# A change to a kernel

A Trainium2 kernel in raw Bass. Each change is traced through the code before it is run; then its result is given, and at the end why.

## The inputs

The reference program's inputs, by name, type and shape:

~~~text
x: float32 [12500, 32]
src: int32 [200000]
dst: int32 [200000]
edge_attr_16: float32 [200000, 16]
edge_attr_32: float32 [200000, 32]
L0_gnn_w: float32 [4, 32, 32]
L0_gnn_fc_w: float32 [1, 64]
L0_gnn_fc_b: float32 [1]
L0_gnn_bias: float32 [32]
L1_gnn_W1: float32 [32, 16]
L1_gnn_b1: float32 [16]
L1_gnn_W2: float32 [16, 32]
L1_gnn_b2: float32 [32]
L1_gnn_W3: float32 [32, 16]
L1_gnn_b3: float32 [16]
L1_gnn_W4: float32 [16, 32]
L1_gnn_b4: float32 [32]
L2_gnn_W1: float32 [80, 56]
L2_gnn_b1: float32 [56]
L2_gnn_W2: float32 [56, 32]
L2_gnn_b2: float32 [32]
L3_gnn_g: float32 [1, 32]
~~~

## The kernel

This version passes the check below. Parts that the changes do not touch are left out, as marked.

~~~python
import concourse.bass as bass
from concourse import mybir
from contextlib import ExitStack
f32 = mybir.dt.float32
bf16 = mybir.dt.bfloat16
i32 = mybir.dt.int32
ALU = mybir.AluOpType
ACT = mybir.ActivationFunctionType
AX = mybir.AxisListType
P = 128
N, E, F, HEADS, HID = 12500, 200000, 32, 4, 16
ATTR, MID = 16, 56
NJ = 100
NP_REAL = N // NJ
T = 1600
EP_REAL = E // T
N_PAD, E_PAD = P * NJ, P * T
TB = 32
NIT = T // (2 * TB)
CH = 8
STEPS = TB // CH
BIG = 3.4e38
MAGIC = 12582912.0
W_DS = 2 + ATTR + F
W_XA = HEADS + F
W_SS = 1 + W_XA + F
W_V = HEADS * F + HEADS + F
SPLITS = ((0, 112), (112, 125))
def hold(eng, sem, value, tick):
    eng.wait_ge(sem, value)
    eng.sem_inc(tick, 1)
class Build:
    def __init__(self, nc, a, out):
        self.nc, self.a, self.out, self.n, self.owned = nc, a, out, 0, {}
    def sb(self, ctx, name, shape, dt=f32):
        self.n += 1
        return ctx.enter_context(self.nc.sbuf_tensor(f"{name}_{self.n}", shape, dt))
    def ps(self, ctx, name, shape, dt=f32):
        self.n += 1
        return ctx.enter_context(self.nc.psum_tensor(f"{name}_{self.n}", shape, dt))
    def sem(self, ctx, name):
        self.n += 1
        s = self.nc.alloc_semaphore(f"{name}_{self.n}")
        if id(ctx) not in self.owned:
            self.owned[id(ctx)] = []
            ctx.callback(self.release, id(ctx))
        self.owned[id(ctx)].append(s)
        return s
    def release(self, key):
        self.nc.clear_and_free_semaphores(self.owned.pop(key))
        self.nc.all_engine_barrier()
    def dram(self, name, shape, dt=f32):
        return self.nc.dram_tensor(name, shape, dt, kind="Internal").ap()
    def setup(self, ctx):
        nc, a = self.nc, self.a
        sb = lambda name, shape, dt=f32: self.sb(ctx, name, shape, dt)
        self.irow = sb("irow", [P, P])
        self.ipart = sb("ipart", [P, 1])
        self.inode = sb("inode", [P, NJ])
        self.irow_b = sb("irow_b", [P, P], bf16)
        self.ident = sb("ident", [P, P])
        self.ident_b = sb("ident_b", [P, P], bf16)
        self.tri = sb("tri", [P, P])
# ... lines 64 to 71 stand in the diff
        self.s_v = self.dram("s_v", (E_PAD + 1, W_V))
        self.s_m = self.dram("s_m", (E_PAD + 1, HEADS))
        self.s_1 = self.dram("s_1", (E_PAD + 1, HID))
        self.s_1b = self.dram("s_1b", (E_PAD + 1, HID))
# ... lines 76 to 82 stand in the diff
                nc.gpsimd.iota(self.irow[:], [[1, P]], base=0, channel_multiplier=0,
                               allow_small_or_imprecise_dtypes=True)
                nc.gpsimd.iota(self.ipart[:], [[1, 1]], base=0, channel_multiplier=1,
                               allow_small_or_imprecise_dtypes=True)
                nc.gpsimd.iota(self.inode[:], [[1, NJ]], base=0, channel_multiplier=NJ,
                               allow_small_or_imprecise_dtypes=True)
                pool.drain().then_inc(s_io, 1)
            @block.vector
            def _(v):
# ... lines 92 to 96 left out
                v.drain().then_inc(s_ms, 1)
                v.wait_ge(s_io, 1)
# ... lines 99 to 103 left out
                v.wait_ge(s_in, 16 * 6)
                nc.vector.tensor_copy(self.edge[:, 0:T, :], ki[:])
            @block.sync
            def _(sp):
                sp.wait_ge(s_ms, 1)
                for lo, hi in SPLITS:
                    sp.dma_start(self.x[lo:hi], a["x"].rearrange("(p j) f -> p j f", j=NJ)[lo:hi]).then_inc(s_in, 16)
                    with nc.allow_non_contiguous_dma(reason="keys interleaved"):
                        for k, name in ((0, "dst"), (1, "src")):
                            sp.dma_start(ki[lo:hi, :, k], a[name].rearrange("(p t) -> p t", t=T)[lo:hi]).then_inc(s_in, 16)
                n = 0
# ... lines 115 to 174 stand in the diff
                    nc.vector.tensor_tensor(cnt[:], cnt[:], H[:, k, :], ALU.add)
                v.drain()
                nc.vector.tensor_tensor_scan(incl[:], self.ones[:, 0:NJ], cnt[:], 0.0, ALU.mult, ALU.add)
                v.drain().then_inc(s_rs, 1)
                v.wait_ge(s_pre, 1)
                nc.vector.tensor_tensor(start[:], incl[:], cnt[:], ALU.subtract)
# ... lines 181 to 188 left out
                nc.vector.tensor_scalar(t1[:], self.inode[:], float(E_PAD), None, ALU.add)
                nc.vector.scalar_tensor_tensor(t2[:], start[:], -1.0 - E_PAD, cnt[:], ALU.add, ALU.add)
                v.drain()
                nc.vector.tensor_tensor(start[:], start[:], t1[:], ALU.subtract)
                nc.vector.tensor_tensor(t2[:], t2[:], full[:], ALU.mult)
                v.drain()
                nc.vector.tensor_tensor(start[:], start[:], full[:], ALU.mult)
# ... lines 196 to 224 stand in the diff
            pT = self.ps(c, "pT", [P, CH, P], bf16)
# ... lines 226 to 233 stand in the diff
            s_pay = self.sem(c, "s_pay")
            extra = prepare(c)
            nload = loads(None, None, None, None, extra)
            block = c.enter_context(nc.Block())
            NS = 2 * STEPS
            target = rows
            @block.vector
            def _(v):
                def onehots(s, buf):
                    for k in range(CH):
                        t = s * CH + k
                        nc.vector.tensor_scalar(ohp[:, buf, k, :], self.irow_b[:], kb[:, 0, t:t + 1], None, ALU.is_equal)
# ... lines 246 to 288 stand in the diff
                    for k in range(CH):
                        mm = nc.tensor.transpose(pT[:, k, :], ohp[:, buf, k, :], self.ident_b[:])
# ... lines 291 to 319 stand in the diff
                    for s in range(NS):
                        h = s // STEPS
                        if s % STEPS == 0:
                            hold(pool, s_pay, i * 2 + h + 1, tick)
                        hold(pool, s_pos, i * NS + s + 1, tick)
# ... lines 325 to 328 left out
                for h in range(2):
                    pool.wait_ge(s_sc[h], NIT * TB * 16)
            @block.sync
            def _(sp):
                sp.wait_ge(s_prep, 1)
                for h in range(2):
                    loads(sp, 0, h, (pay, s_ld[h]), extra)
                with sp.Fori(0, NIT - 1) as i:
                    for h in range(2):
                        hold(sp, s_sc[h], (i + 1) * (TB * 16), tick)
# ... lines 339 to 349 stand in the diff
                    at = bass.ds((i * 2 + h) * TB, TB)
                    for lo, hi in SPLITS:
                        sp.dma_start(pay[lo:hi, h, :, 2:2 + ATTR], a16[lo:hi, at, :]).then_inc(done, 16)
                        sp.dma_start(pay[lo:hi, h, :, 2 + ATTR:W_DS], a32[lo:hi, at, :]).then_inc(done, 16)
# ... lines 354 to 360 stand in the diff
            "contm": self.sb(ctx, "contm", [P, T]),
            "fix": self.sb(ctx, "fix", [P, 1], i32),
            "w": self.sb(ctx, "w", [P, P]),
            "wm": self.sb(ctx, "wm", [P, P]),
        }
    def order(self, ctx, key, o=None):
        nc = self.nc
        o = o or self.order_tiles(ctx)
        with ExitStack() as c:
            prev = self.sb(c, "prev", [P, 1])
            last = self.sb(c, "lastk", [P, 1])
# ... lines 372 to 375 left out
            s_a, s_b, s_w, s_m = (self.sem(c, n_) for n_ in ("s_a", "s_b", "s_w", "s_m"))
            block = c.enter_context(nc.Block())
            @block.sync
            def _(sp):
                sp.wait_ge(s_a, 1)
                sp.dma_start(prev[1:P, :], last[0:P - 1, :]).then_inc(s_b, 16)
                sp.wait_ge(s_b, 16)
            @block.tensor
            def _(pe):
                pe.wait_ge(s_w, 1)
                nc.tensor.matmul(pw[:], wb[:], self.ident[:], start=True, stop=True).then_inc(s_m, 1)
            @block.vector
            def _(v):
                nc.vector.memset(prev[:], -1.0)
                nc.vector.tensor_copy(last[:], key[:, T - 1:T])
                v.drain().then_inc(s_a, 1)
# ... lines 392 to 394 left out
                v.wait_ge(s_b, 16)
# ... lines 396 to 413 left out
                v.wait_ge(s_m, 1)
# ... lines 415 to 420 left out
    def join(self, o, tail, W, s, is_max):
# ... lines 422 to 425 left out
        with ExitStack() as c:
# ... lines 427 to 432 left out
            s_t, s_s, s_b, s_g, s_r, s_o, s_d = (self.sem(c, n) for n in ("s_t", "s_s", "s_b", "s_g", "s_r", "s_o", "s_d"))
            block = c.enter_context(nc.Block())
            @block.tensor
            def _(pe):
                for k, (lo, hi) in enumerate(groups):
                    if k:
                        pe.wait_ge(s_d, k)
                    nc.tensor.transpose(pt[0:hi - lo, :], tail[:, lo:hi], self.ident[:]).then_inc(s_t, 1)
                    pe.wait_ge(s_s, k + 1)
                    nc.tensor.transpose(pb[:, 0:hi - lo], sT[0:hi - lo, 0:P], self.ident[0:hi - lo, 0:hi - lo]).then_inc(s_b, 1)
            @block.vector
            def _(v):
                nc.vector.memset(sT[:], neutral)
                v.drain()
                for k, (lo, hi) in enumerate(groups):
# ... lines 448 to 453 left out
                    v.wait_ge(s_b, k + 1)
# ... lines 455 to 460 left out
            def _(pool):
                nc.gpsimd.indirect_dma_start(row[:], None, s[:, :], bass.IndirectOffsetOnAxis(o["fix"][:, 0:1], 0)).then_inc(s_g, 16)
                pool.wait_ge(s_r, 1)
                nc.gpsimd.indirect_dma_start(s[:, :], bass.IndirectOffsetOnAxis(o["fix"][:, 0:1], 0), row[:], None).then_inc(s_o, 16)
                pool.wait_ge(s_o, 16)
    def fetch(self, s, idx, out):
        nc = self.nc
        with ExitStack() as c:
            s_g = self.sem(c, "s_g")
            block = c.enter_context(nc.Block())
            @block.gpsimd
            def _(pool):
                for j in range(NJ):
                    nc.gpsimd.indirect_dma_start(out[:, j, :], None, s[:, :], bass.IndirectOffsetOnAxis(idx[:, j:j + 1], 0)).then_inc(s_g, 16)
                pool.wait_ge(s_g, 16 * NJ)
    def spread(self, z, idx, rows, table=None):
        nc = self.nc
        with ExitStack() as c:
            s_g, s_t = self.sem(c, "s_g"), self.sem(c, "s_t")
# ... lines 480 to 485 stand in the diff
                    pool.wait_ge(s_g, 16 * NJ)
            @block.sync
            def _(sp):
                if table is not None:
                    sp.dma_start(table.rearrange("(p j) f -> p j f", j=NJ), rows[:]).then_inc(s_t, 16)
                    sp.wait_ge(s_t, 16)
    def first_rows(self, table, idx, out):
        nc = self.nc
        with ExitStack() as c:
            s_g = self.sem(c, "s_g")
            block = c.enter_context(nc.Block())
            @block.gpsimd
            def _(pool):
                nc.gpsimd.indirect_dma_start(out[:], None, table[:, :], bass.IndirectOffsetOnAxis(idx, 0)).then_inc(s_g, 16)
                pool.wait_ge(s_g, 16)
    def dense(self, src, J, K, M, weights, post):
        nc = self.nc
        G = NJ // J
        with ExitStack() as c:
# ... lines 505 to 507 left out
            s_t, s_c, s_m, s_p = (self.sem(c, n) for n in ("s_t", "s_c", "s_m", "s_p"))
            block = c.enter_context(nc.Block())
            @block.tensor
            def _(pe):
                for g in range(G + 1):
# ... lines 513 to 517 left out
                    if g >= 1:
# ... lines 519 to 521 left out
                        nc.tensor.matmul(po[(g - 1) % 2][:], xT[0:J * K, (g - 1) % 2, :], weights, start=True, stop=True).then_inc(s_m, 1)
            @block.scalar
            def _(act):
                for g in range(G):
                    act.wait_ge(s_t, g + 1)
                    if g >= 2:
                        act.wait_ge(s_m, g - 1)
                    nc.scalar.copy(xT[0:J * K, g % 2, :], pt[g % 2][0:J * K, :]).then_inc(s_c, 1)
            @block.vector
            def _(v):
                for g in range(G):
                    v.wait_ge(s_m, g + 1)
                    post(v, g, po[g % 2])
                    v.drain().then_inc(s_p, 1)
    def block_diagonal(self, ctx, w, K, M, J=4, transform=None):
        nc = self.nc
        wd = self.sb(ctx, "wd", [P, J * M])
        with ExitStack() as c:
            s_z, s_l = self.sem(c, "s_z"), self.sem(c, "s_l")
            block = c.enter_context(nc.Block())
            @block.vector
            def _(v):
                nc.vector.memset(wd[:], 0.0)
                v.drain().then_inc(s_z, 1)
            @block.sync
            def _(sp):
                sp.wait_ge(s_z, 1)
                for j in range(J):
                    sp.dma_start(wd[j * K:(j + 1) * K, j * M:(j + 1) * M], w).then_inc(s_l, 16)
                sp.wait_ge(s_l, 16 * J)
        return wd[0:J * K, :]
    def row_of(self, ctx, b, n, J=1):
        nc = self.nc
        t = self.sb(ctx, "bias", [P, J, n])
        with ExitStack() as c:
            s_l = self.sem(c, "s_l")
            block = c.enter_context(nc.Block())
            @block.sync
            def _(sp):
                for j in range(J):
                    sp.dma_start(t[:, j, :], b.rearrange("(o n) -> o n", o=1).to_broadcast([P, n])).then_inc(s_l, 16)
                sp.wait_ge(s_l, 16 * J)
        return t
    def norm(self, y):
        nc = self.nc
        with ExitStack() as c:
            m, q = self.sb(c, "m", [P, NJ]), self.sb(c, "q", [P, NJ])
            sq = self.sb(c, "sq", [P, NJ, F])
            s_v, s_q = self.sem(c, "s_v"), self.sem(c, "s_q")
# ... lines 571 to 591 left out
            def _(act):
                act.wait_ge(s_v, 1)
                nc.scalar.activation(q[:], q[:], ACT.Sqrt).then_inc(s_q, 1)
    def dst_order(self, ctx):
# ... lines 596 to 598 left out
        with ExitStack() as c:
            s_l = self.sem(c, "s_l")
            block = c.enter_context(nc.Block())
            @block.sync
            def _(sp):
                with nc.allow_non_contiguous_dma(reason="key columns of the sorted rows"):
                    sp.dma_start(self.edge[:, 0:T, :], self.ds.rearrange("(p t) w -> p t w", t=T)[:, :, 0:2]).then_inc(s_l, 16)
                sp.wait_ge(s_l, 16)
            @block.vector
            def _(v):
                v.wait_ge(s_l, 16)
                nc.vector.tensor_copy(self.src_i[:], self.edge[:, 0:T, 1])
                nc.vector.tensor_copy(self.key0_i[:], self.edge[:, 0:1, 0])
        return self.order(ctx, self.edge[:, 0:T, 0])
    def attention(self, d, first_d):
# ... lines 614 to 620 stand in the diff
                xa = self.sb(c, "xa", [P, NJ, W_XA])
                w_s = self.sb(c, "w_s", [F, HEADS, F])
                fc = self.sb(c, "fc", [F, 2 * F])
                fcb = self.sb(c, "fcb", [P, 1])
                pr = self.sb(c, "pr", [F, 2, HEADS, F])
                u = self.sb(c, "u", [F, 2 * HEADS])
                ud = self.sb(c, "ud", [P, 4 * 2 * HEADS])
                with ExitStack() as cc:
                    s_l, s_u, s_d = (self.sem(cc, n) for n in ("s_l", "s_u", "s_d"))
                    block = cc.enter_context(nc.Block())
                    @block.sync
                    def _(sp):
                        sp.dma_start(w_s[:], a["L0_gnn_w"].rearrange("h f o -> f h o")).then_inc(s_l, 16)
                        sp.dma_start(fc[:], a["L0_gnn_fc_w"].to_broadcast([F, 2 * F])).then_inc(s_l, 16)
                        sp.dma_start(fcb[:], a["L0_gnn_fc_b"].rearrange("(o n) -> o n", o=1).to_broadcast([P, 1])).then_inc(s_l, 16)
# ... lines 636 to 656 left out
            dsv = self.ds.rearrange("(p t) w -> p t w", t=T)
            def prepare(c):
# ... lines 659 to 663 left out
            def loads(sp, i, h, to, extra):
                if sp is not None:
# ... lines 666 to 668 left out
                    sp.dma_start(pay[:, h, :, 1 + W_XA:W_SS], dsv[:, at, 2 + ATTR:W_DS]).then_inc(done, 16)
                return 2
            def fill(v, i, h, pay, extra):
                zt, carry, cb = extra
                at = bass.ds((i * 2 + h) * TB, TB)
                nc.vector.tensor_copy(cb[:], d["cont"][:, at])
                nc.vector.tensor_copy(pay[:, h, :, 0], self.edge[:, at, 1])
                v.drain()
                for f in range(W_XA):
# ... lines 678 to 684 stand in the diff
            s = self.order_tiles(o_ctx)
            with ExitStack() as c:
                ka = self.sb(c, "ka", [P, T, 1 + HEADS])
                s_l = self.sem(c, "s_l")
                with ExitStack() as cc:
                    block = cc.enter_context(nc.Block())
                    @block.sync
                    def _(sp):
                        sp.dma_start(ka[:], ssv[:, :, 0:1 + HEADS]).then_inc(s_l, 16)
                        sp.wait_ge(s_l, 16)
                    @block.vector
                    def _(v):
                        v.wait_ge(s_l, 16)
                        nc.vector.tensor_copy(key0[:], ka[:, 0:1, 0])
                self.order(None, ka[:, :, 0], s)
                with ExitStack() as cc:
                    s_v, s_o = self.sem(cc, "s_v"), self.sem(cc, "s_o")
                    block = cc.enter_context(nc.Block())
                    @block.vector
                    def _(v):
                        for k in range(HEADS):
                            nc.vector.tensor_tensor_scan(ka[:, :, 1 + k], s["contm"][:], ka[:, :, 1 + k], -BIG, ALU.min, ALU.max)
                        v.drain().then_inc(s_v, 1)
                    @block.sync
                    def _(sp):
                        sp.wait_ge(s_v, 1)
                        sp.dma_start(self.s_m[0:E_PAD].rearrange("(p t) w -> p t w", t=T), ka[:, :, 1:1 + HEADS]).then_inc(s_o, 16)
                        sp.wait_ge(s_o, 16)
# ... lines 713 to 720 left out
                    def _(v):
                        nc.vector.tensor_tensor(mx[:], mx[:], ab[:, :, 0:HEADS], ALU.add)
                        v.drain()
                        nc.vector.scalar_tensor_tensor(ab[:, :, HEADS:], mx[:], 0.2, mx[:], ALU.mult, ALU.max)
# ... lines 725 to 732 left out
    def attention_edges(self, s, tail, key0, e_d, ssv):
# ... lines 734 to 736 left out
        with ExitStack() as c:
# ... lines 738 to 740 left out
            V = self.sb(c, "V", [P, 2, TB, W_V])
# ... lines 742 to 745 left out
            s_ld = [self.sem(c, "s_ld") for _ in range(2)]
            s_st = [self.sem(c, "s_st") for _ in range(2)]
            s_e, s_p, s_r, s_v, tick = (self.sem(c, n) for n in ("s_e", "s_p", "s_r", "s_v", "tick"))
# ... lines 749 to 779 left out
            def _(act):
                with act.Fori(0, NIT) as i:
                    for h in range(2):
                        hold(act, s_e, i * 2 + h + 1, tick)
                        nc.scalar.activation(p[:, h], e[:, h], ACT.Exp).then_inc(s_p, 1)
# ... lines 785 to 817 left out
                def _(sp):
                    sp.dma_start(w[:], a["L0_gnn_w"].rearrange("h f o -> (h f) o")).then_inc(s_l, 16)
# ... lines 820 to 841 left out
    def gather_sum(self, d, y_d, s_dram, tail):
        nc = self.nc
        sv = s_dram[0:E_PAD].rearrange("(p t) w -> p t w", t=T)
        with ExitStack() as c:
            buf = self.sb(c, "buf", [P, 2, TB, HID])
# ... lines 847 to 854 left out
            def _(act):
                with act.Fori(0, NIT) as i:
                    for h in range(2):
                        hold(act, s_free[h], i + 1, tick)
                        nc.scalar.copy(idx[:, h, :], self.src_i[:, bass.ds((i * 2 + h) * TB, TB)]).then_inc(s_i, 1)
            @block.gpsimd
            def _(pool):
                with pool.Fori(0, NIT) as i:
                    for h in range(2):
                        hold(pool, s_i, i * 2 + h + 1, tick)
                        for t in range(TB):
                            nc.gpsimd.indirect_dma_start(buf[:, h, t, :], None, y_d[:, :],
                                                         bass.IndirectOffsetOnAxis(idx[:, h, t:t + 1], 0)).then_inc(s_g[h], 16)
# ... lines 868 to 915 left out
                    def _(v):
                        nc.vector.tensor_tensor(h[:], h[:], y[:], ALU.add)
                        v.drain()
                        nc.vector.tensor_tensor(h[:], h[:], b_in[:].to_broadcast([P, NJ, HID]), ALU.add)
                        v.drain()
                        nc.vector.tensor_scalar(h[:], h[:], 0.0, None, ALU.max)
# ... lines 922 to 935 left out
    def edge_mlp(self, d, first_d, last_d):
        nc, a = self.nc, self.a
        D = 2 * F + ATTR
        with ExitStack() as top:
# ... lines 940 to 943 left out
            dsv = self.ds.rearrange("(p t) w -> p t w", t=T)
            sv = self.s_2[0:E_PAD].rearrange("(p t) w -> p t w", t=T)
            with ExitStack() as c:
# ... lines 947 to 951 left out
                V = self.sb(c, "V", [P, 2, TB, F])
# ... lines 953 to 957 left out
                pT = [self.ps(c, "pT", [D, 4 * P]) for _ in range(2)]
# ... lines 959 to 961 left out
                with ExitStack() as cc:
                    s_m, s_l = self.sem(cc, "s_m"), self.sem(cc, "s_l")
                    block = cc.enter_context(nc.Block())
                    @block.vector
                    def _(v):
                        nc.vector.memset(w1[:], 0.0)
                        nc.vector.memset(b1[:], 1.0)
                        nc.vector.memset(tail[:], -BIG)
                        v.drain().then_inc(s_m, 1)
# ... lines 971 to 983 left out
                s_i, s_f, s_T, s_c, s_1, s_h, s_2, s_y, s_v, s_free, s_z, tick = (self.sem(c, n) for n in names)
# ... lines 985 to 1010 left out
                def _(pool):
                    with pool.Fori(0, NIT) as i:
                        for h in range(2):
                            hold(pool, s_i, i * 2 + h + 1, tick)
                            for t in range(TB):
                                nc.gpsimd.indirect_dma_start(et[:, h, t, 0:F], None, x_d[:, :],
                                                             bass.IndirectOffsetOnAxis(idx[:, h, t:t + 1], 0)).then_inc(s_g[h], 16)
                @block.vector
                def _(v):
# ... lines 1020 to 1028 left out
                    with v.Fori(0, NIT) as i:
# ... lines 1030 to 1036 left out
                        for h in range(2):
                            for q in range(NQ):
                                hold(v, s_z, (i * 2 + h) * NQ + q + 1, tick)
                                nc.vector.scalar_tensor_tensor(hT[:, q % 2, :], zT[:, q % 2, :], 0.01, zT[:, q % 2, :],
                                                               ALU.mult, ALU.max).then_inc(s_h, 1)
# ... lines 1042 to 1050 left out
                def _(pe):
                    with pe.Fori(0, NIT) as i:
                        for h in range(2):
                            hold(pe, s_g[h], (i + 1) * (16 * TB), tick)
                            hold(pe, s_f, i * 2 + h + 1, tick)
                            for q in range(NQ + 2):
                                n = (i * 2 + h) * NQ
                                if q < NQ:
                                    for k in range(4):
                                        mm = nc.tensor.transpose(pT[q % 2][:, k * P:(k + 1) * P], et[:, h, 4 * q + k, :], self.ident[:])
                                    mm.then_inc(s_T, 1)
# ... lines 1062 to 1064 left out
                                if q >= 2:
# ... lines 1066 to 1068 left out
                                    for k in range(4):
                                        mm = nc.tensor.matmul(p2[:, 4 * (q - 2) + k, :], hT[:, (q - 2) % 2, k * P:(k + 1) * P], w2[:],
                                                              start=True, stop=True)
                            mm.then_inc(s_2, 1)
                            hold(pe, s_y, i * 2 + h + 1, tick)
                @block.scalar
                def _(act):
                    with act.Fori(0, NIT) as i:
                        for h in range(2):
                            n = (i * 2 + h) * NQ
                            for q in range(NQ + 1):
                                if q < NQ:
                                    hold(act, s_T, n + q + 1, tick)
                                    nc.scalar.copy(eT[:, q % 2, :], pT[q % 2][:]).then_inc(s_c, 1)
                                if q >= 1:
                                    hold(act, s_1, n + q, tick)
                                    nc.scalar.activation(zT[:, (q - 1) % 2, :], p1[(q - 1) % 2][:], ACT.Identity,
                                                         bias=b1[0:MID + 1, 0:1]).then_inc(s_z, 1)
                            hold(act, s_2, i * 2 + h + 1, tick)
                            for k in range(2):
                                o = slice(k * TB // 2, (k + 1) * TB // 2)
                                last = nc.scalar.copy(V[:, h, o, :], p2[:, o, :])
                            last.then_inc(s_y, 1)
# ... lines 1092 to 1098 left out
                    def _(v):
                        nc.vector.tensor_tensor(y[:], y[:], self.x[:], ALU.max)
                        v.drain()
                        nc.vector.tensor_tensor(y[:], y[:], self.x[:], ALU.add)
                self.norm(y)
    def finish(self):
        nc = self.nc
        with ExitStack() as c:
# ... lines 1107 to 1110 left out
                def _(v):
                    nc.vector.tensor_tensor(y[:], self.x[:], self.edge_sum[:], ALU.add)
            self.norm(y)
            s_o = self.sem(c, "s_o")
            block = c.enter_context(nc.Block())
            @block.sync
            def _(sp):
                for lo, hi in SPLITS:
                    sp.dma_start(self.out.rearrange("(p j) f -> p j f", j=NJ)[lo:hi], self.x[lo:hi]).then_inc(s_o, 16)
# ... lines 1120 to 1125 stand in the diff
            self.sort_by_dst(first_d, last_d)
            d = self.dst_order(top)
            self.attention(d, first_d)
            self.gin(d, last_d)
            self.edge_mlp(d, first_d, last_d)
            self.finish()
_INS = ["x", "src", "dst", "edge_attr_16", "edge_attr_32", "L0_gnn_w", "L0_gnn_fc_w", "L0_gnn_fc_b", "L0_gnn_bias",
# ... lines 1133 to 1148 left out
~~~

## The check

Each version is built for the chip and then run in the instruction-level simulator with its race detector on. The run must end, and the outputs must be finite and agree with the reference within bounds. A version can fail by a data race, a semaphore race, a deadlock, NaN or inf, wrong values, a read of memory that it has not written, or a refusal by the build. The simulator fills memory that was never written with NaN and refuses most reads of bytes that still belong to an earlier tile.

## Change 1, to the kernel above

~~~diff
--- before.py
+++ after.py
@@ -64,8 +64,8 @@
         self.tri_b = sb("tri_b", [P, P], bf16)
         self.ones = sb("ones", [P, P])
         self.x = sb("x", [P, NJ, F])
-        self.zero = sb("zero", [P, 1600])
-        self.edge = sb("edge", [P, T + CH, 2])
+        self.zero = sb("zero", [P, T // 2])
+        self.edge = sb("edge", [P, T + 2 * CH, 2])
         self.z_x = self.dram("z_x", (E_PAD + N_PAD, W_XA))
         self.z_e = self.dram("z_e", (E_PAD + N_PAD, 2 * HEADS))
         self.z_2 = self.dram("z_2", (E_PAD + N_PAD, F))
@@ -76,7 +76,8 @@
         self.s_2 = self.dram("s_2", (E_PAD + 1, F))
         with ExitStack() as c:
             ki = self.sb(c, "ki", [P, T, 2], i32)
-            s_in, s_z, s_io, s_ms = (self.sem(c, n) for n in ("s_in", "s_z", "s_io", "s_ms"))
+            s_in, s_io, s_ms = (self.sem(c, n) for n in ("s_in", "s_io", "s_ms"))
+            self.s_z = self.sem(ctx, "s_z")
             block = c.enter_context(nc.Block())
             @block.gpsimd
             def _(pool):
@@ -115,60 +116,57 @@
                 for z in (self.z_x, self.z_e, self.z_2):
                     w = z.shape[1]
                     rows = z[0:E_PAD].rearrange("(p t) w -> p (t w)", p=P)
-                    for k in range(w):
-                        sp.dma_start(rows[:, k * T:(k + 1) * T], self.zero[:]).then_inc(s_z, 16)
+                    for k in range(2 * w):
+                        sp.dma_start(rows[:, k * T // 2:(k + 1) * T // 2], self.zero[:]).then_inc(self.s_z, 16)
                         n += 1
                 for s in (self.s_v, self.s_m, self.s_1, self.s_1b, self.s_2):
-                    sp.dma_start(s[E_PAD:E_PAD + 1, :], self.zero[0:1, 0:s.shape[1]]).then_inc(s_z, 16)
+                    sp.dma_start(s[E_PAD:E_PAD + 1, :], self.zero[0:1, 0:s.shape[1]]).then_inc(self.s_z, 16)
                     n += 1
-                sp.wait_ge(s_z, 16 * n)
-                sp.wait_ge(s_in, 16 * 6)
-    def csr(self, ctx, which, first=None, last=None):
-        nc = self.nc
-        kp = self.sb(ctx, "kp", [P, T + CH])
-        kj = self.sb(ctx, "kj", [P, T + CH])
-        C = self.sb(ctx, "C", [P, CH, NJ])
-        first = first or self.sb(ctx, "first", [P, NJ], i32)
-        last = last or self.sb(ctx, "last", [P, NJ], i32)
+                self.zeroed = 16 * n
+    def csr(self, ctx, digits, which, C, first, last):
+        nc = self.nc
+        kp, kj = digits
         with ExitStack() as c:
             H = self.sb(c, "H", [P, CH, NJ])
             cnt, incl, start, full, t1, t2 = (self.sb(c, n, [P, NJ]) for n in ("cnt", "incl", "start", "full", "t1", "t2"))
-            kb = self.sb(c, "kb", [P, 2, 2 * TB])
+            kbp = self.sb(c, "kbp", [P, 2 * TB])
+            kbj = self.sb(c, "kbj", [P, 2 * TB])
             ohp = self.sb(c, "ohp", [P, 2, CH, P], bf16)
             ohj = self.sb(c, "ohj", [P, 2, CH, P], bf16)
             Hp = self.ps(c, "Hp", [P, 2, CH, P])
             pre = self.ps(c, "pre", [P, 1])
-            s_oh, s_h, s_rs, s_pre, tick = (self.sem(c, n) for n in ("s_oh", "s_h", "s_rs", "s_pre", "tick"))
+            names = ("s_dig", "s_kp", "s_oj", "s_op", "s_mm", "s_add", "s_rs", "s_pre", "tick")
+            s_dig, s_kp, s_oj, s_op, s_mm, s_add, s_rs, s_pre, tick = (self.sem(c, n) for n in names)
             block = c.enter_context(nc.Block())
             NS = 2 * STEPS
+            GS = NS // 2
             @block.vector
             def _(v):
                 key = self.edge[:, :, which]
                 nc.vector.memset(H[:], 0.0)
+                nc.vector.memset(Hp[:, 1], 0.0)
                 nc.vector.tensor_scalar(kp[:], key, 1.0 / NJ, -0.495, ALU.mult, ALU.add)
                 v.drain()
                 nc.vector.tensor_scalar(kp[:], kp[:], MAGIC, MAGIC, ALU.add, ALU.subtract)
-                v.drain()
+                v.drain().then_inc(s_dig, 1)
                 nc.vector.scalar_tensor_tensor(kj[:], kp[:], -float(NJ), key, ALU.mult, ALU.add)
                 v.drain()
-                v.sem_inc(s_h, 1)
                 with v.Fori(0, NIT) as i:
-                    nc.vector.tensor_copy(kb[:, 0, :], kp[:, bass.ds(i * 2 * TB, 2 * TB)])
-                    nc.vector.tensor_copy(kb[:, 1, :], kj[:, bass.ds(i * 2 * TB, 2 * TB)])
+                    nc.vector.tensor_copy(kbj[:], kj[:, bass.ds(i * 2 * TB, 2 * TB)])
                     v.drain()
                     for s in range(NS):
+                        hold(v, s_mm, i * NS + s + 1, tick)
                         for k in range(CH):
-                            t = s * CH + k
-                            nc.vector.tensor_scalar(ohp[:, s % 2, k, :], self.irow_b[:], kb[:, 0, t:t + 1], None, ALU.is_equal)
-                            nc.vector.tensor_scalar(ohj[:, s % 2, k, 0:NJ], self.irow_b[:, 0:NJ], kb[:, 1, t:t + 1], None, ALU.is_equal)
-                        v.drain().then_inc(s_oh, 1)
-                        hold(v, s_h, i * NS + s + 1, tick)
-                        if s > 0:
-                            nc.vector.tensor_tensor(H[:], H[:], Hp[:, (s - 1) % 2, :, 0:NJ], ALU.add)
-                            v.drain()
-                    hold(v, s_h, i * NS + NS + 1, tick)
-                    nc.vector.tensor_tensor(H[:], H[:], Hp[:, (NS - 1) % 2, :, 0:NJ], ALU.add)
+                            oh = nc.vector.tensor_scalar(ohj[:, s % 2, k, 0:NJ], self.irow_b[:, 0:NJ],
+                                                         kbj[:, s * CH + k:s * CH + k + 1], None, ALU.is_equal)
+                        oh.then_inc(s_oj, 1)
+                        if s % GS == 1:
+                            nc.vector.tensor_tensor(H[:], H[:], Hp[:, (s // GS + 1) % 2, :, 0:NJ], ALU.add)
+                            v.drain().then_inc(s_add, 1)
                     v.drain()
+                v.wait_ge(s_mm, NIT * NS + 2)
+                nc.vector.tensor_tensor(H[:], H[:], Hp[:, 1, :, 0:NJ], ALU.add)
+                v.drain()
                 nc.vector.tensor_tensor(cnt[:], H[:, 0, :], H[:, 1, :], ALU.add)
                 for k in range(2, CH):
                     v.drain()
@@ -196,29 +194,47 @@
                 nc.vector.tensor_scalar(last[:], t2[:], float(E_PAD), None, ALU.add)
                 v.drain()
                 nc.vector.tensor_tensor(first[:], start[:], t1[:], ALU.add)
+            @block.gpsimd
+            def _(pool):
+                pool.wait_ge(s_dig, 1)
+                with pool.Fori(0, NIT) as i:
+                    hold(pool, s_mm, i * NS + 2, tick)
+                    nc.gpsimd.tensor_copy(kbp[:], kp[:, bass.ds(i * 2 * TB, 2 * TB)]).then_inc(s_kp, 1)
+                    hold(pool, s_kp, i + 1, tick)
+                    for s in range(NS):
+                        hold(pool, s_mm, i * NS + s + 1, tick)
+                        for k in range(CH):
+                            oh = nc.gpsimd.tensor_scalar(ohp[:, s % 2, k, :], self.irow_b[:], kbp[:, s * CH + k:s * CH + k + 1], None, ALU.is_equal)
+                        oh.then_inc(s_op, 1)
             @block.tensor
             def _(pe):
+                pe.sem_inc(s_mm, 1)
+                pe.sem_inc(s_mm, 1)
+                pe.sem_inc(s_add, 1)
                 with pe.Fori(0, NIT) as i:
                     for s in range(NS):
-                        hold(pe, s_oh, i * NS + s + 1, tick)
+                        hold(pe, s_oj, i * NS + s + 1, tick)
+                        hold(pe, s_op, i * NS + s + 1, tick)
+                        if s % GS == 0:
+                            hold(pe, s_add, i * 2 + s // GS + 1, tick)
                         for k in range(CH):
-                            mm = nc.tensor.matmul(Hp[:, s % 2, k, 0:NJ], ohp[:, s % 2, k, :], ohj[:, s % 2, k, 0:NJ],
-                                                  start=True, stop=True)
-                        mm.then_inc(s_h, 1)
+                            mm = nc.tensor.matmul(Hp[:, s // GS, k, 0:NJ], ohp[:, s % 2, k, :], ohj[:, s % 2, k, 0:NJ],
+                                                  start=(s % GS == 0 and k % 4 == 0), stop=(s % GS == GS - 1),
+                                                  skip_group_check=True)
+                        mm.then_inc(s_mm, 1)
                 pe.wait_ge(s_rs, 1)
                 nc.tensor.matmul(pre[:], self.tri[:], incl[:, NJ - 1:NJ], start=True, stop=True).then_inc(s_pre, 1)
-        return kp, kj, C, first, last
     def sort(self, digits, C, W, rows, prepare, loads, fill):
         nc = self.nc
         kp, kj = digits
         with ExitStack() as c:
             pay = self.sb(c, "pay", [P, 2, TB, W])
             pos = self.sb(c, "pos", [P, 2, TB], i32)
-            kb = self.sb(c, "kb", [P, 2, 2 * TB + CH])
-            ohp = self.sb(c, "ohp", [P, 2, CH, P], bf16)
-            ohj = self.sb(c, "ohj", [P, 2, CH, P], bf16)
-            ohT = self.sb(c, "ohT", [P, CH, P])
-            ohTb = self.sb(c, "ohTb", [P, CH, P], bf16)
+            kb = self.sb(c, "kb", [P, 2, 2 * TB + 2 * CH])
+            ohp = self.sb(c, "ohp", [P, 4, CH, P], bf16)
+            ohj = self.sb(c, "ohj", [P, 4, CH, P], bf16)
+            ohT = self.sb(c, "ohT", [P, 2, CH, P])
+            ohTb = self.sb(c, "ohTb", [P, 2, CH, P], bf16)
             Lm = self.sb(c, "Lm", [P, CH, P], bf16)
             g = self.sb(c, "g", [P, CH, NJ])
             posf = self.sb(c, "posf", [P, CH])
@@ -226,8 +242,8 @@
             pS = self.ps(c, "pS", [P, CH, P])
             pD = self.ps(c, "pD", [P, CH, P])
             pG = self.ps(c, "pG", [P, CH, P])
-            names = ("s_oh", "s_T", "s_cp", "s_S", "s_L", "s_G", "s_C", "s_pos", "tick", "s_pre")
-            s_oh, s_T, s_cp, s_S, s_L, s_G, s_C, s_pos, tick, s_prep = (self.sem(c, n) for n in names)
+            names = ("s_oh", "s_T", "s_cp", "s_S", "s_L", "s_G", "s_C", "s_D", "s_pos", "tick", "s_pre")
+            s_oh, s_T, s_cp, s_S, s_L, s_G, s_C, s_D, s_pos, tick, s_prep = (self.sem(c, n) for n in names)
             s_ld = [self.sem(c, "s_ld") for _ in range(2)]
             s_sc = [self.sem(c, "s_sc") for _ in range(2)]
             s_free = [self.sem(c, "s_free") for _ in range(2)]
@@ -246,43 +262,47 @@
                         nc.vector.tensor_scalar(ohj[:, buf, k, 0:NJ], self.irow_b[:, 0:NJ], kb[:, 1, t:t + 1], None, ALU.is_equal)
                     v.drain().then_inc(s_oh, 1)
                 nc.vector.memset(pay[:], 0.0)
-                nc.vector.tensor_copy(kb[:, 0, 0:CH], kp[:, 0:CH])
-                nc.vector.tensor_copy(kb[:, 1, 0:CH], kj[:, 0:CH])
+                nc.vector.tensor_copy(kb[:, 0, 0:2 * CH], kp[:, 0:2 * CH])
+                nc.vector.tensor_copy(kb[:, 1, 0:2 * CH], kj[:, 0:2 * CH])
                 v.drain().then_inc(s_prep, 1)
                 onehots(0, 0)
+                onehots(1, 1)
+                v.drain()
                 with v.Fori(0, NIT) as i:
-                    nc.vector.tensor_copy(kb[:, 0, :], kp[:, bass.ds(i * 2 * TB, 2 * TB + CH)])
-                    nc.vector.tensor_copy(kb[:, 1, :], kj[:, bass.ds(i * 2 * TB, 2 * TB + CH)])
-                    v.drain()
+                    nc.vector.tensor_copy(kb[:, 0, :], kp[:, bass.ds(i * 2 * TB, 2 * TB + 2 * CH)])
+                    nc.vector.tensor_copy(kb[:, 1, :], kj[:, bass.ds(i * 2 * TB, 2 * TB + 2 * CH)])
                     for s in range(NS):
                         h = s // STEPS
                         if s % STEPS == 0:
                             hold(v, s_ld[h], (i + 1) * (16 * nload), tick)
+                            v.drain()
                             fill(v, i, h, pay, extra)
                             v.drain().then_inc(s_pay, 1)
                         hold(v, s_S, i * NS + s + 1, tick)
-                        nc.vector.tensor_tensor(Lm[:], pS[:], self.tri_b[:].unsqueeze(1).to_broadcast([P, CH, P]), ALU.mult)
-                        v.drain().then_inc(s_L, 1)
-                        onehots(s + 1, (s + 1) % 2)
+                        nc.vector.tensor_tensor(Lm[:], pS[:], self.tri_b[:].unsqueeze(1).to_broadcast([P, CH, P]), ALU.mult).then_inc(s_L, 1)
+                        onehots(s + 2, (s + 2) % 4)
                         hold(v, s_G, i * NS + s + 1, tick)
-                        nc.vector.tensor_tensor(g[:], pG[:, :, 0:NJ], ohj[:, s % 2, :, 0:NJ], ALU.mult)
-                        nc.vector.tensor_tensor(C[:], C[:], pD[:, :, 0:NJ], ALU.add)
-                        v.drain().then_inc(s_C, 1)
+                        hold(v, s_D, i * NS + s + 1, tick)
+                        nc.vector.tensor_tensor(C[:], C[:], pD[:, :, 0:NJ], ALU.add).then_inc(s_C, 1)
+                        nc.vector.tensor_tensor(g[:], pG[:, :, 0:NJ], ohj[:, s % 4, :, 0:NJ], ALU.mult)
+                        v.drain()
                         nc.vector.tensor_reduce(posf[:], g[:], AX.X, ALU.add)
                         v.drain()
                         o = (s % STEPS) * CH
                         nc.vector.tensor_copy(pos[:, h, o:o + CH], posf[:]).then_inc(s_pos, 1)
+                    v.drain()
             @block.scalar
             def _(act):
-                def copies():
-                    nc.scalar.copy(ohT[:], pT[:])
-                    nc.scalar.copy(ohTb[:], pT[:]).then_inc(s_cp, 1)
-                act.wait_ge(s_T, 1)
-                copies()
+                def copies(buf):
+                    nc.scalar.copy(ohTb[:, buf], pT[:])
+                    nc.scalar.copy(ohT[:, buf], pT[:]).then_inc(s_cp, 1)
+                for n in range(2):
+                    act.wait_ge(s_T, n + 1)
+                    copies(n)
                 with act.Fori(0, NIT) as i:
                     for s in range(NS):
-                        hold(act, s_T, i * NS + s + 2, tick)
-                        copies()
+                        hold(act, s_T, i * NS + s + 3, tick)
+                        copies(s % 2)
             @block.tensor
             def _(pe):
                 def turn(buf):
@@ -291,29 +311,32 @@
                     mm.then_inc(s_T, 1)
                 def pairs(buf):
                     for k in range(CH):
-                        nc.tensor.matmul(pS[:, k, :], ohTb[:, k, :], ohTb[:, k, :], start=True, stop=True)
+                        mm = nc.tensor.matmul(pS[:, k, :], ohTb[:, buf, k, :], ohTb[:, buf, k, :], start=True, stop=True)
+                    mm.then_inc(s_S, 1)
                 def counts(buf):
                     for k in range(CH):
                         mm = nc.tensor.matmul(pD[:, k, 0:NJ], ohp[:, buf, k, :], ohj[:, buf, k, 0:NJ], start=True, stop=True)
-                    mm.then_inc(s_S, 1)
+                    mm.then_inc(s_D, 1)
                 pe.wait_ge(s_oh, 1)
                 turn(0)
                 pe.wait_ge(s_cp, 1)
                 pairs(0)
                 counts(0)
+                pe.wait_ge(s_oh, 2)
+                turn(1)
                 with pe.Fori(0, NIT) as i:
                     for s in range(NS):
                         hold(pe, s_L, i * NS + s + 1, tick)
                         for k in range(CH):
-                            nc.tensor.matmul(pG[:, k, 0:NJ], ohT[:, k, :], C[:, k, :], start=True, stop=False)
-                            mm = nc.tensor.matmul(pG[:, k, 0:NJ], Lm[:, k, :], ohj[:, s % 2, k, 0:NJ], start=False, stop=True)
+                            nc.tensor.matmul(pG[:, k, 0:NJ], ohT[:, s % 2, k, :], C[:, k, :], start=True, stop=False)
+                            mm = nc.tensor.matmul(pG[:, k, 0:NJ], Lm[:, k, :], ohj[:, s % 4, k, 0:NJ], start=False, stop=True)
                         mm.then_inc(s_G, 1)
-                        hold(pe, s_oh, i * NS + s + 2, tick)
-                        turn((s + 1) % 2)
                         hold(pe, s_cp, i * NS + s + 2, tick)
                         pairs((s + 1) % 2)
                         hold(pe, s_C, i * NS + s + 1, tick)
-                        counts((s + 1) % 2)
+                        counts((s + 1) % 4)
+                        hold(pe, s_oh, i * NS + s + 3, tick)
+                        turn((s + 2) % 4)
             @block.gpsimd
             def _(pool):
                 with pool.Fori(0, NIT) as i:
@@ -339,11 +362,16 @@
                         loads(sp, i + 1, h, (pay, s_ld[h]), extra)
     def sort_by_dst(self, first_d, last_d):
         nc, a = self.nc, self.a
-        with ExitStack() as c:
-            kp, kj, C, _, _ = self.csr(c, 0, first_d, last_d)
-            self.ds = self.dram("ds", (E_PAD, W_DS))
-            a16 = a["edge_attr_16"].rearrange("(p t) f -> p t f", t=T)
-            a32 = a["edge_attr_32"].rearrange("(p t) f -> p t f", t=T)
+        self.ds = self.dram("ds", (E_PAD, W_DS))
+        a16 = a["edge_attr_16"].rearrange("(p t) f -> p t f", t=T)
+        a32 = a["edge_attr_32"].rearrange("(p t) f -> p t f", t=T)
+        dsv = self.ds.rearrange("(p t) w -> p t w", t=T)
+        with ExitStack() as c:
+            digits = [self.sb(c, n, [P, T + 2 * CH]) for n in ("kp", "kj")]
+            C = self.sb(c, "C", [P, CH, NJ])
+            falls = self.sb(c, "falls", [P, 1], i32)
+            self.lay_down(falls, dsv, a16, a32)
+            self.csr(c, digits, 0, C, first_d, last_d)
             def loads(sp, i, h, to, extra):
                 if sp is not None:
                     pay, done = to
@@ -354,7 +382,60 @@
                 return 4
             def fill(v, i, h, pay, extra):
                 nc.vector.tensor_copy(pay[:, h, :, 0:2], self.edge[:, bass.ds((i * 2 + h) * TB, TB), :])
-            self.sort((kp, kj), C, W_DS, self.ds, lambda c: None, loads, fill)
+            self.laid_down()
+            unsorted = nc.values_load(falls[0:1, 0:1], min_val=0, max_val=E_PAD)
+            with nc.If(unsorted > 0):
+                self.sort(digits, C, W_DS, self.ds, lambda c: None, loads, fill)
+    def lay_down(self, falls, dsv, a16, a32):
+        nc = self.nc
+        self.s_lay = self.sem(self.top, "s_lay")
+        with ExitStack() as c:
+            prev, last, n = (self.sb(c, k, [P, 1]) for k in ("prev", "lastk", "n"))
+            lt = self.sb(c, "lt", [P, T])
+            pn = self.ps(c, "pn", [P, 1])
+            s_a, s_b, s_n, s_m = (self.sem(c, k) for k in ("s_a", "s_b", "s_n", "s_m"))
+            block = c.enter_context(nc.Block())
+            @block.vector
+            def _(v):
+                key = self.edge[:, 0:T, 0]
+                nc.vector.memset(prev[:], -1.0)
+                nc.vector.tensor_copy(last[:], key[:, T - 1:T])
+                v.drain().then_inc(s_a, 1)
+                nc.vector.tensor_tensor(lt[:, 1:T], key[:, 1:T], key[:, 0:T - 1], ALU.is_lt)
+                v.wait_ge(s_b, 16)
+                nc.vector.tensor_tensor(lt[:, 0:1], key[:, 0:1], prev[:], ALU.is_lt)
+                v.drain()
+                nc.vector.reduce_sum(n[:], lt[:], AX.X)
+                v.drain().then_inc(s_n, 1)
+                v.wait_ge(s_m, 1)
+                nc.vector.tensor_copy(falls[:], pn[:])
+            @block.tensor
+            def _(pe):
+                pe.wait_ge(s_n, 1)
+                nc.tensor.matmul(pn[:], self.ones[:], n[:], start=True, stop=True).then_inc(s_m, 1)
+            @block.sync
+            def _(sp):
+                sp.wait_ge(s_a, 1)
+                sp.dma_start(prev[1:P, :], last[0:P - 1, :]).then_inc(s_b, 16)
+                sp.wait_ge(s_b, 16)
+            @block.scalar
+            def _(act):
+                pads = self.ds[E:E_PAD].rearrange("a w -> (a w)").rearrange("(p c) -> p c", p=P)
+                piece = pads.shape[1] // 3
+                for k in range(3):
+                    act.dma_start(pads[:, k * piece:(k + 1) * piece], self.zero[:, 0:piece]).then_inc(self.s_lay, 16)
+                act.wait_ge(self.s_lay, 48)
+                with nc.allow_non_contiguous_dma(reason="key columns"):
+                    act.dma_start(dsv[:, :, 0:2], self.edge[:, 0:T, :]).then_inc(self.s_lay, 16)
+                for lo, hi in SPLITS:
+                    act.dma_start(dsv[lo:hi, :, 2:2 + ATTR], a16[lo:hi]).then_inc(self.s_lay, 16)
+                    act.dma_start(dsv[lo:hi, :, 2 + ATTR:W_DS], a32[lo:hi]).then_inc(self.s_lay, 16)
+    def laid_down(self):
+        nc = self.nc
+        with nc.Block() as block:
+            @block.sync
+            def _(sp):
+                sp.wait_ge(self.s_lay, 16 * 8)
     def order_tiles(self, ctx):
         return {
             "cont": self.sb(ctx, "cont", [P, T]),
@@ -480,6 +561,8 @@
             block = c.enter_context(nc.Block())
             @block.gpsimd
             def _(pool):
+                if z is not None:
+                    pool.wait_ge(self.s_z, self.zeroed)
                 for j in range(NJ if z is not None else 0):
                     nc.gpsimd.indirect_dma_start(z[:, :], bass.IndirectOffsetOnAxis(idx[:, j:j + 1], 0), rows[:, j, :], None).then_inc(s_g, 16)
                 if z is not None:
@@ -614,7 +697,11 @@
         nc, a = self.nc, self.a
         with ExitStack() as top:
             ab = self.sb(top, "ab", [P, NJ, 2 * HEADS])
-            kp, kj, C, first_s, last_s = self.csr(top, 1)
+            first_s, last_s = (self.sb(top, n, [P, NJ], i32) for n in ("first_s", "last_s"))
+            sorting = top.enter_context(ExitStack())
+            digits = [self.sb(sorting, n, [P, T + 2 * CH]) for n in ("kp", "kj")]
+            C = self.sb(sorting, "C", [P, CH, NJ])
+            self.csr(sorting, digits, 1, C, first_s, last_s)
             self.ss = self.dram("ss", (E_PAD, W_SS))
             xa_d = self.dram("xa_d", (N_PAD, W_XA))
             with ExitStack() as c:
@@ -678,7 +765,8 @@
                     nc.vector.tensor_tensor_scan(pay[:, h, :, 1 + f], cb[:], zt[:, h, :, f], carry[:, f:f + 1], ALU.mult, ALU.add)
                 v.drain()
                 nc.vector.tensor_copy(carry[:], pay[:, h, TB - 1, 1:1 + W_XA])
-            self.sort((kp, kj), C, W_SS, self.ss, prepare, loads, fill)
+            self.sort(digits, C, W_SS, self.ss, prepare, loads, fill)
+            sorting.close()
             o_ctx = top.enter_context(ExitStack())
             ssv = self.ss.rearrange("(p t) w -> p t w", t=T)
             key0 = self.sb(o_ctx, "key0", [P, 1], i32)
@@ -1120,6 +1208,7 @@
                 sp.wait_ge(s_o, 32)
     def program(self):
         with ExitStack() as top:
+            self.top = top
             self.setup(top)
             self.edge_sum = self.sb(top, "edge_sum", [P, NJ, F])
             first_d, last_d = self.sb(top, "first_d", [P, NJ], i32), self.sb(top, "last_d", [P, NJ], i32)
~~~

### Trace

1. Hunks in order.
 - Setup: `zero` becomes [P, 800], `edge` [P, 1616, 2]; `s_z` moves to the outer context.
 - Zero fills: halved and doubled in count; SP waits on `s_z` and `s_in` go; `self.zeroed` is kept.
 - `csr`: tiles come from the caller; one-hots split between Vector (`ohj`) and Pool (`ohp`); `Hp` accumulates four steps per half; semaphores `s_mm`, `s_oj`, `s_op`, `s_add`, `s_kp`, `s_dig`.
 - `sort`: `ohp`/`ohj` get 4 buffers, `ohT`/`ohTb` 2, new `s_D`, one-hots two steps ahead.
 - `sort_by_dst`: `lay_down`, `laid_down`, `nc.If` around the sort.
 - `spread` waits on `self.s_z`; `attention` scopes its digits; `program` sets `self.top`.

2. Zero fills. Widths 36, 8, 32 give 72+16+64 = 152 DMAs, plus 5 single rows = 157, `zeroed` = 2512, a wait for the full total. The widest row is 164 ≤ 800. Scatters into `z` follow `pool.wait_ge(self.s_z, self.zeroed)`. `s_in` is still waited at 96 by Vector before `ki` is read, so `ki` is safe to free.

3. Does every reader of row `E_PAD` come after a `spread` with a table `z`? The call sites are left out. No printed line shows an earlier reader.

4. `edge` columns 1600..1615: who writes them? The memsets lie in left-out lines 92 to 96. `tensor_copy(self.edge[:, 0:T, :], ki[:])` covers only 0..1599, so the tail comes from an unseen memset of unseen extent. This stays open and carries no finding.

5. `csr` counts: NIT=25, NS=8, GS=4. PE raises `s_mm` to 2 and `s_add` to 1. At step n, Vector and Pool wait for `s_mm` n+1, so groups up to n-2 are done, and buffer n%2 is free. PE group n waits `s_oj` and `s_op` at n+1. No cycle: both producers may run two groups ahead.

6. `Hp` halves: 8·512 B = 4096 B, two banks each. At i=0, s=1 Vector adds half 1, which is its own drained memset 0, and raises `s_add` by one. At s=5 it waits `s_mm` ≥ 6, groups 0..3 done, and reads half 0 while PE writes half 1. At i=1, s=1 it waits 10, groups 0..7 done, and reads half 1. PE at (i, 0) wants 2i+1: the initial one plus 2i adds, the last being half 0 of i-1. At (i, 4) it wants 2i+2, including the add of half 1. At the end `s_mm` ≥ 202, then half 1 is added. No bank is shared between Vector and PE.

7. Is `s_add` incremented ambiguously? PE's own `sem_inc(s_add, 1)` and Vector's first add are not ordered with each other: Vector has seen only the two `s_mm` increments. PE's first wait, for 1, stands after its own increment in program order, so it is always met by that one. The wait for 2 needs both; Vector's second add needs group 3, which lies after PE's increment. Every wait therefore gets the work it needs. A checker that dislikes any two unordered increments could still object, so some risk stays.

8. Flags: `start` at s%4==0 and k=0 or 4, one per bank. The Trainium skill's PSUM page says a start clears the bits of the whole 2 KiB bank, and a matmul without it overwrites where bits are clear and adds where set. So k=1..3 overwrite at s=0 and add at s=1..3; all 128 partitions are covered. Correct sums.

9. Pool: `s_dig` follows the drained `kp`. `kbp` is rewritten at `s_mm` ≥ 8i+2, when all earlier `ohp` groups are consumed, and read after `s_kp` ≥ i+1. Operands are SBUF only. Whether the builder takes `is_equal` on Pool is not shown; the Trainium skill does not say. The last of eight instructions carries `s_op`; each core runs its share in order and the increment needs all cores, so the earlier seven are covered.

10. `sort` Vector loop. `kb` reads at i=24 end at 1536+80 = 1616, the tile width. The drain after the `kb` copies is gone; at s=0 `v.drain()` before `fill` replaces it before `onehots` reads `kb`. Step 7 uses t up to 79. Buffer (n+2)%4 last served n-2; Vector has waited `s_D` ≥ n, and PE completes in order, so `counts(n-1)` implies n-2 is over.

11. `s_C` now fires before `g` reads `pG`. Can PE overwrite `pG`? After `s_C` PE does `counts` (pD) and `turn` (pT); `pG` is next written after `s_L` n+2, whose Lm product follows `g` and its drain. Closed. C is changed after `s_G` n+1, so the reads of C are over; the next pG follows PE's hold on `s_C`.

12. PE and ACT. Prologue: turn(0), `s_cp` 1, pairs(0), counts(0), turn(1). Step 0: pG(0) with ohT[0], `s_cp` ≥ 2, pairs(1), `s_C` ≥ 1, counts(1), `s_oh` ≥ 3, turn(2). Vector raises `s_oh` to 3 before it waits on `s_G`. Step 100: `s_cp` ≥ 102 and `s_oh` ≥ 103. Step 199: `s_oh` ≥ 202 of 202 and ACT `s_T` ≥ 202 of 202. ACT fills ohT[n%2] for n+2 only after turn(n+2), behind pG(n). pT is rewritten only after `s_cp` n+2. Lm is rewritten after `s_G`. No deadlock, no stale buffer.

13. Banks: pT 1, pS 2, pD 2, pG 2 = 7 of 8. SBUF growth in `sort` is 14 KiB, partly offset by `zero`; the attention sort comes to about 140 KiB, far from the limit.

14. `lay_down`: pads are 4800·50/128 = 1875 columns, three pieces of 625 ≤ 800. Wait 48, then keys and four attribute DMAs on disjoint columns; total 8, matching `16 * 8`. `lt` column 0 uses `prev`, set to -1 in partition 0; other partitions receive the preceding last key. The matmul with `ones` puts the sum in every partition. PSUM write and read are ordered by `s_m`.

15. `laid_down` waits for all eight before either the scatter rewrites `ds` or `dst_order` overwrites `edge`. If no key falls, `ds` already holds the keys in order with zero attributes in pads, as a sort would give. The sort inside `nc.If` opens and closes its own semaphores; every engine takes the same branch on `falls`.

16. `sorting.close()` comes after the sort, and `first_s`, `last_s` sit outside it. Nothing printed reads the digits afterwards.

17. Weighing: no printed line leads to a failure. The riskiest new access is PE's restart of an `Hp` half, closed by `hold(pe, s_add, i * 2 + s // GS + 1, tick)`. Residual risks, in order of meeting: the builder's view of the Pool comparison, the unseen memset of the longer `edge` tail, and the unordered first increments of `s_add`. The forecast is a pass.

Verdict before the run: it passes the check (chance of passing: 66 in 100).

### Result

The version passed the check.

## Why change 1 passed

A near version failed with a data race:

~~~text
RaceCondition: Single-core race (core 0)
WRITE(kbp_42) without proper synchronization with prior op READ(kbp_42) which is Pool instruction #67, but this WRITE is only synchronized with Pool instructions through #66.
Prior Instruction I-623 :  PL TensorScalarPtr out=[dt.bfloat16@ohp_44_set+1024:[[2048, 128], [1, 128]]] in=[dt.bfloat16@irow_b_4_set:[[128, 128], [1, 128]], dt.float32@kbp_42_set+56:[[64, 128], [1, 1]]] op0=AluOpType.is_equal reverse0=False op1=AluOpType.bypass reverse1=False apply_transpose=False is_tensor_scalar_addr=False is_scalar_tensor_tensor=False is_tensor_tensor_scan=False negate_second_output=False 
[cut]
~~~

From that version to this one:

~~~diff
--- before.py
+++ after.py
@@ -199,5 +199,5 @@
                 pool.wait_ge(s_dig, 1)
                 with pool.Fori(0, NIT) as i:
-                    hold(pool, s_mm, i * NS + 1, tick)
+                    hold(pool, s_mm, i * NS + 2, tick)
                     nc.gpsimd.tensor_copy(kbp[:], kp[:, bass.ds(i * 2 * TB, 2 * TB)]).then_inc(s_kp, 1)
                     hold(pool, s_kp, i + 1, tick)
~~~

The place most easily broken is Pool's rewrite of `kbp` at the top of each trip of `csr`. `s_mm` starts at 2 and rises once per matmul group, so `hold(pool, s_mm, i * NS + 2, tick)` at i=1 waits for 10. That needs all eight groups of trip 0. The last group held `s_op` at 8, which Pool's last one-hot of step 7 raises, so every read of `kbp` is over.

The near version waited for `i * NS + 1`, which is 9 at i=1: groups 0 to 6 only. Its message names the read `kbp_42_set+56` into `ohp_44_set+1024`. Element 56 is step 7, k=0, and 1024 is buffer 1, or 7 % 2. That is the first read that the weaker wait leaves out. The rule comes from the message: Pool program order does not count as synchronization between a read and a later write.

On the chip, copy and comparison both use `kbp` from partition 0, so each Q7 core rewrites only bytes that it read itself. The Trainium skill's GPSIMD page gives the hazard for partitions that a different core wrote. The near version's fault is therefore likely a checker matter (not run on a chip).

The trace in hindsight. Step 9 decided it: "`kbp` is rewritten at `s_mm` ≥ 8i+2, when all earlier `ohp` groups are consumed", the exact value that the near version lacked. Step 17 nevertheless ranked the `Hp` restart as riskiest. In this check the pass settles the Pool comparison of step 9, the longer `edge` tail of step 4 and the unordered first increments of `s_add` in step 7. Steps 3 and 4 rested on left-out lines, and the 140 KiB of step 13 on a sum not shown.

To carry over. When work in a loop moves to Pool, count the semaphore at the rewrite of each single-buffered tile: unless an explicit drain stands between, the wait must cover the previous trip's last reader, one group more than a two-buffer wait such as `i * NS + s + 1` gives at s=0.
